# A change to a kernel

A Trainium2 kernel in raw Bass. Each change is traced through the code before it is run; then its result is given, and at the end why.

## The inputs

The reference program's inputs, by name, type and shape:

~~~text
x: float32 [8, 512, 256]
ctx_1024: float32 [8, 512, 256]
g_xattn: float32 [1]
g_ffn: float32 [1]
L0_xattn_Wq: float32 [256, 256]
L0_xattn_bq: float32 [256]
L0_xattn_Wk: float32 [256, 256]
L0_xattn_bk: float32 [256]
L0_xattn_Wv: float32 [256, 256]
L0_xattn_bv: float32 [256]
L0_xattn_Wo: float32 [256, 256]
L0_xattn_bo: float32 [256]
L0_ffn_gate_w: float32 [8, 256]
L0_ffn_gate_b: float32 [8]
L0_ffn_expert_w: float32 [8, 256, 256]
L0_ffn_expert_b: float32 [8, 256]
~~~

## The kernel

This version passes the check below. Parts that the changes do not touch are left out, as marked.

~~~python
from contextlib import ExitStack
import concourse.bass as bass
from concourse import mybir
F32 = mybir.dt.float32
F16 = mybir.dt.float16
ALU = mybir.AluOpType
ACT = mybir.ActivationFunctionType
AX = mybir.AxisListType
P = 128
BLK = 64
EPS = 1e-5
WS = 64.0
MASKED = -61440.0
ONEHOT = 32768.0
def flamingo_layer(nc, x, ctx_in, g_xattn, g_ffn, Wq, bq, Wk, bk, Wv, bv, Wo, bo,
                   gate_w, gate_b, expert_w, expert_b, out):
    B, S, D = x.shape
    E = gate_w.shape[0]
    H = 16
    DK = D // H
    TP = S // P
    KC = D // P
    HH = H // KC
    NB = S // BLK
    V1 = DK + 1
    NEB = E * D // 512
    QS = WS * DK ** -0.5
    SC = WS * WS
    KW = BLK + S
    assert D == 2 * P and S == 4 * P and DK == 16 and E == 8 and P == 2 * BLK
    with ExitStack() as stack:
        def sb(name, shape, dt=F32):
            return stack.enter_context(nc.sbuf_tensor(name, shape, dt))
        def sem(name):
            return stack.enter_context(nc.semaphore(name))
# ... lines 36 to 41 left out
        acc = sb("acc", [P, TP, D])
# ... lines 43 to 45 left out
        y2T = sb("y2T", [P, 2, KC, S], F16)
        qs = sb("qs", [P, 2, KC, S], F16)
        ks = sb("ks", [P, 2, KC, S], F16)
        q_op = sb("q_op", [P, H, S], F16)
        k_op = sb("k_op", [P, H * 2 * KW], F16)
        vv = sb("vv", [P, 2, 2, TP, H, V1], F16)
        pf = sb("pf", [P, 2, 2 * 512])
        pr = sb("pr", [P, 3, 2, 2 * 512], F16)
        mx = sb("mx", [P, TP, H])
        mxT = sb("mxT", [H, 2, S], F16)
# ... lines 56 to 60 left out
        eT = sb("eT", [P, 2, KC, E * D], F16)
# ... lines 62 to 65 left out
        ident = sb("ident", [P, P])
# ... lines 67 to 101 left out
        gs = sb("gs", [P, TP, E])
        g3 = sb("g3", [P, TP, 3 * E], F16)
        g3T = sb("g3T", [3 * E, S], F16)
        free = sb("free", [P, 4])
        ps = stack.enter_context(nc.psum_tensor("ps", [P, 8, 512], F32))
# ... lines 107 to 116 left out
        s_q, s_k, s_v = sem("q_product"), sem("k_product"), sem("v_product")
        s_qh, s_ql, s_kh, s_kl = sem("q_hi"), sem("q_lo"), sem("k_hi"), sem("k_lo")
        s_vh, s_vl = sem("v_hi"), sem("v_lo")
        n_st, n_v2, n_mr = sem("stacked"), sem("v_shifted"), sem("max_rows")
        s_sc, s_mx = sem("scores"), sem("maxima")
        s_mt, s_mh, s_ml = sem("max_transposed"), sem("max_hi"), sem("max_lo")
        s_st, s_ph, s_pf, s_pl = sem("scores_t"), sem("probs_hi"), sem("probs"), sem("probs_lo")
        s_av, s_a = sem("av_product"), sem("att_done")
        s_at, s_ah, s_al = sem("att_transposed"), sem("attT_hi"), sem("attT_lo")
        s_wo, s_x1 = sem("wo_product"), sem("x1_done")
        s_mv2, s_y2 = sem("stats2"), sem("y2_done")
        s_yt, s_yh, s_yl = sem("y2_transposed"), sem("y2T_hi"), sem("y2T_lo")
        s_lg, s_ls, s_ex, s_geq, s_cmp = (
            sem("logits"), sem("logits_less_max"), sem("gate_exp"), sem("experts_equal"), sem("experts_compared"))
        s_g, s_gT, s_gc = sem("gates_done"), sem("gates_transposed"), sem("gatesT_copied")
        s_b, s_ac = sem("bias_product"), sem("acc_started")
        s_mo = sem("expert_product")
        s_mb = sem("expert_bank_free")
        s_fin, n_out = sem("out_final"), sem("stored")
        c_st1, c_st2, s_rd = sem("vector_stats1"), sem("vector_stats2"), sem("vector_denominators")
        c_gate = sem("vector_gate_chain")
        c_ln1, c_ln2, c_cmp, c_fin = sem("pool_norm1"), sem("pool_norm2"), sem("pool_compare"), sem("pool_final")
        def after(eng, s, value):
            if not (isinstance(value, int) and value <= 0):
                eng.wait_ge(s, value)
        tmp = e_in[:, :, :, :].rearrange("p (u b) q d -> p u b (q d)", u=2)
        def tok(t, i):
            return t.rearrange("b (c p) d -> b p c d", p=P)[i]
        def window(h, b):
            at = (2 * h + b % 2) * KW + b * BLK
            return k_op[:, at:at + 2 * BLK]
        def q_block(h, b):
            return q_op[:, h, b * BLK:(b + 1) * BLK]
        WQ, WK, WV, WO = range(4)
        FIRST_BANKS = (4, 5, 6, 7)
        PASSES = [(0, 0), (0, 1), (1, 0)]
        NPREP = 4 + KC * NEB + 1
        N_POOL_CONSTS = 15
        block = stack.enter_context(nc.Block())
        @block.sync
        def _(sp):
# ... lines 158 to 169 left out
            def load_next(i):
                sp.wait_ge(s_res, i + 1)
                sp.dma_start(x_in[:], tok(x, i + 1)).then_inc(n_x, 16)
                sp.wait_ge(s_ct, KC * (i + 1))
                sp.dma_start(c_in[:], tok(ctx_in, i + 1)).then_inc(n_ctx, 16)
# ... lines 175 to 192 left out
            def shift_v(i):
                sp.wait_ge(s_vl, 2 * (i + 1))
                sp.dma_start(vv[BLK:P, :, 0, :, :, :], vv[0:BLK, :, 1, :, :, :]).then_inc(n_v2, 16)
                sp.dma_start(vv[0:BLK, :, 0, 1:TP, :, :], vv[BLK:P, :, 1, 0:TP - 1, :, :]).then_inc(n_v2, 16)
            def max_rows(i):
                sp.wait_ge(s_ml, i + 1)
                for part in range(2):
                    r = 3 * DK + part
                    sp.dma_start(q_op[r:r + 1, :, :], mxT[:, part, :]).then_inc(n_mr, 16)
            def store(j, t):
                sp.wait_ge(s_fin, TP * j + t + 3)
                sp.dma_start(tok(out, j)[:, t, :], acc[:, t, :]).then_inc(n_out, 16)
            def batch(i, experts, more):
                if more:
                    load_next(i)
                max_rows(i)
                if experts:
                    store(i - 1, 0)
                    store(i - 1, 1)
                if more:
                    stack_k(i + 1)
                    stack_q(i + 1)
                if experts:
                    store(i - 1, 2)
                if more:
                    shift_v(i + 1)
                if experts:
                    store(i - 1, 3)
# ... lines 221 to 225 left out
                batch(i, True, True)
            batch(B - 1, True, False)
            for t in range(TP):
                store(B - 1, t)
            sp.wait_ge(n_out, 16 * TP * B + 16)
        @block.tensor
        def _(pe):
# ... lines 233 to 239 left out
            def transpose(bank, src, k, done):
                for t in range(TP):
                    mm = pe.transpose(ps[:, bank, t * P:(t + 1) * P], src[:, t, k * P:(k + 1) * P], ident[:, :])
                mm.then_inc(done, 1)
            def y1_transposes(i, k):
                pe.wait_ge(s_y1, TP * (i + 1))
                transpose(6 + k, y1, k, s_xt)
            def ctx_transposes(i):
                pe.wait_ge(n_ctx, 16 * (i + 1))
                for k in range(KC):
                    transpose(4 + k, c_in, k, s_ct)
# ... lines 251 to 258 left out
            def project_qk(i):
                pe.wait_ge(s_cl, KC * (i + 1))
                for j in range(KC):
                    project(4, WK, cT, j, s_k)
                pe.wait_ge(s_xl, KC * (i + 1))
                for j in range(KC):
                    project(6, WQ, y1T, j, s_q)
            def by_token(bank, src, w, done):
                for t in range(TP):
                    n = 0
                    for k in range(KC):
                        for a, b in PASSES:
                            mm = pe.matmul(ps[:, bank + t // 2, (t % 2) * D:(t % 2 + 1) * D],
                                           src[:, a, k, t * P:(t + 1) * P], wT[:, b, w, k, :],
                                           start=n == 0, stop=n == 5)
                            n += 1
                    if t % 2:
                        mm.then_inc(done, 1)
            def project_v(i):
                pe.wait_ge(s_ql, KC * (i + 1))
                by_token(6, cT, WV, s_v)
            def gates_transposed(j):
                pe.wait_ge(s_g, j + 1)
                for t in range(TP):
                    mm = pe.transpose(ps[0:3 * E, 2, :].bitcast(F16)[:, t * P:(t + 1) * P], g3[:, t, :], ident16[:, :])
                mm.then_inc(s_gT, 1)
            def gate_bias(j):
                pe.wait_ge(s_gc, j + 1)
                for t in range(TP):
                    mm = pe.matmul(ps[:, 3 - t // 2, (t % 2) * D:(t % 2 + 1) * D], g3T[:, t * P:(t + 1) * P], eb3[:, :],
                                   start=True, stop=True)
                    if t % 2:
                        mm.then_inc(s_b, 1)
            def experts(j, t, banks):
                for e in banks:
                    pe.wait_ge(s_mb, TP * NEB * j + NEB * t + e + 1)
                    m = 0
                    for k in range(KC):
                        for a, w in PASSES:
                            mm = pe.matmul(ps[:, e % 2, :], y2T[:, a, k, t * P:(t + 1) * P],
                                           eT[:, w, k, e * 512:(e + 1) * 512], start=m == 0, stop=m == 5)
                            m += 1
                    mm.then_inc(s_mo, 1)
            def first_pass(i, g):
                c, hq = divmod(g, 4)
                bank = FIRST_BANKS[g % 4]
                if g == 0:
                    pe.wait_ge(n_st, 16 * 13 * (i + 1))
                if g == 2:
                    pe.wait_ge(s_vl, 2 * (i + 1))
                if g >= 4:
                    pe.wait_ge(s_mx, 4 * TP * i + g - 3)
                for hh in range(4):
                    for par in range(2):
                        h, b = 4 * hq + hh, 2 * c + par
                        mm = pe.matmul(ps[BLK * par:BLK * (par + 1), bank, hh * P:(hh + 1) * P],
                                       q_block(h, b), window(h, b), start=True, stop=True)
                mm.then_inc(s_sc, 1)
            def max_transposes(i):
                pe.wait_ge(s_mx, 4 * TP * (i + 1))
                after(pe, s_ac, 2 * i)
                for t in range(TP):
                    mm = pe.transpose(ps[0:H, 2, t * P:(t + 1) * P], mx[:, t, :], ident[:, :])
                mm.then_inc(s_mt, 1)
            def second_pass(i, u):
                c, half = divmod(u, 2)
                if u == 0:
                    pe.wait_ge(n_mr, 32 * (i + 1))
                if u >= 2:
                    pe.wait_ge(s_pf, 2 * TP * i + u - 1)
                for hh in range(HH):
                    for par in range(2):
                        h, b = HH * half + hh, 2 * c + par
                        col = (2 * hh + par) * BLK
                        mm = pe.matmul(ps[:, 2 + 2 * (u % 2) + col // 512, col % 512:col % 512 + BLK],
                                       window(h, b), q_block(h, b), start=True, stop=True)
                mm.then_inc(s_st, 1)
            def values(i, u):
                c, half = divmod(u, 2)
                pe.wait_ge(s_pl, 2 * TP * i + u + 1)
                if u == 0:
                    pe.wait_ge(n_v2, 32 * (i + 1))
                if u >= 2:
                    pe.wait_ge(s_a, 2 * TP * i + u - 1)
                for hh in range(HH):
                    for n, (a, b) in enumerate(PASSES):
                        mm = pe.matmul(ps[:, 6 + half, hh * 2 * V1:(hh + 1) * 2 * V1],
                                       pr[:, u % 3, a, hh * P:(hh + 1) * P], vv[:, b, :, c, HH * half + hh, :],
                                       start=n == 0, stop=n == 2)
                mm.then_inc(s_av, 1)
            def output_projection(i):
                pe.wait_ge(s_al, KC * (i + 1))
                by_token(2, attT, WO, s_wo)
            def gate_logits(i, with_experts):
                pe.wait_ge(s_yl, KC * (i + 1))
                after(pe, s_mb, TP * NEB * i + 1 if with_experts else 0)
                for t in range(TP):
                    n = 0
                    for k in range(KC):
                        for a, w in PASSES:
                            mm = pe.matmul(ps[:, 0, t * E:(t + 1) * E], y2T[:, a, k, t * P:(t + 1) * P],
                                           gwT[:, w, k, :], start=n == 0, stop=n == 5)
                            n += 1
                mm.then_inc(s_lg, 1)
            def batch(i, with_experts, more):
                for g in range(4 if with_experts else 0, 4 * TP):
                    first_pass(i, g)
                    if with_experts:
                        if g in (5, 6, 10, 12):
                            experts(i - 1, 0, [(5, 6, 10, 12).index(g)])
                        if g == 7:
                            gates_transposed(i - 1)
                        if g == 9:
                            gate_bias(i - 1)
                        if g == 14:
                            experts(i - 1, 1, [0])
                max_transposes(i)
                if with_experts:
                    experts(i - 1, 1, [1, 2, 3])
                second_pass(i, 0)
                second_pass(i, 1)
                for u in range(2 * TP):
                    if with_experts and u % 2 == 0:
                        experts(i - 1, 2, [u // 2])
                    if u + 2 < 2 * TP:
                        second_pass(i, u + 2)
                    if with_experts and u == 2 * TP - 1:
                        experts(i - 1, 3, [0])
                    values(i, u)
                if more:
                    pe.wait_ge(s_a, 2 * TP * (i + 1) - 1)
                    y1_transposes(i + 1, 0)
                pe.wait_ge(s_a, 2 * TP * (i + 1))
                for k in range(KC):
                    transpose(2 + k, att, k, s_at)
                if more:
                    y1_transposes(i + 1, 1)
                    ctx_transposes(i + 1)
                output_projection(i)
                if more:
                    project_qk(i + 1)
                if with_experts:
                    experts(i - 1, 3, [1, 2, 3])
                pe.wait_ge(s_y2, TP * (i + 1))
                for k in range(KC):
                    transpose(2 + k, y2, k, s_yt)
                if more:
                    project_v(i + 1)
                gate_logits(i, with_experts)
                if more:
                    for g in range(4):
                        first_pass(i + 1, g)
# ... lines 411 to 440 left out
            gates_transposed(B - 1)
            gate_bias(B - 1)
            for t in range(TP):
                experts(B - 1, t, range(NEB))
        @block.scalar
        def _(act):
            def high(dst, src, ready, count, done, scale=1.0, bias=0.0):
                act.wait_ge(ready, count)
                act.activation(dst, src, ACT.Identity, scale=scale, bias=bias).then_inc(done, 1)
# ... lines 450 to 472 left out
            def norm_high(i):
                for k in range(KC):
                    high(y1T[:, 0, k, :], ps[:, 6 + k, :], s_xt, KC * i + k + 1, s_xh)
                for k in range(KC):
                    high(cT[:, 0, k, :], ps[:, 4 + k, :], s_ct, KC * i + k + 1, s_ch)
            def experts(j, t, e):
                act.wait_ge(s_mo, TP * NEB * j + NEB * t + e + 1)
                if e == 0:
                    if t == 0:
                        act.wait_ge(s_g, j + 1)
                    act.wait_ge(s_fin, TP * j + t + 1)
                for q in range(2):
                    a = act.activation(tmp[:, t % 2, e, q * D:(q + 1) * D], ps[:, e % 2, q * D:(q + 1) * D], ACT.Copy,
                                       scale=gs[:, t, 2 * e + q:2 * e + q + 1])
                a.then_inc(s_mb, 1)
            def qk_high(i):
                after(act, n_st, 16 * 13 * i)
                for j in range(KC):
                    high(ks[:, 0, j, :], ps[:, 4 + j, :], s_k, KC * i + j + 1, s_kh, bias=qkbs[:, 1, j:j + 1])
                for j in range(KC):
                    high(qs[:, 0, j, :], ps[:, 6 + j, :], s_q, KC * i + j + 1, s_qh, bias=qkbs[:, 0, j:j + 1])
# ... lines 494 to 498 left out
            def copy_gates(j):
                act.wait_ge(s_gT, j + 1)
                act.activation(g3T[:, :], ps[0:3 * E, 2, :].bitcast(F16)[:, 0:S], ACT.Copy).then_inc(s_gc, 1)
            def batch(i, with_experts, more):
                if with_experts:
                    experts(i - 1, 0, 0)
                    copy_gates(i - 1)
                    for e in range(1, NEB):
                        experts(i - 1, 0, e)
                    experts(i - 1, 1, 0)
                high(mxT[:, 0, :], ps[0:H, 2, :], s_mt, i + 1, s_mh, scale=1.0 / SC)
                if with_experts:
                    for e in range(1, NEB):
                        experts(i - 1, 1, e)
                for u in range(2 * TP):
                    act.wait_ge(s_st, 2 * TP * i + u + 1)
                    if u >= 3:
                        act.wait_ge(s_av, 2 * TP * i + u - 2)
                    src = ps[:, 2 + 2 * (u % 2):4 + 2 * (u % 2), :].rearrange("p b c -> p (b c)")
                    act.activation(pr[:, u % 3, 0, :], src, ACT.Exp, scale=1.0 / SC).then_inc(s_ph, 1)
                    if u >= 2:
                        act.wait_ge(s_pl, 2 * TP * i + u - 1)
                    act.activation(pf[:, u % 2, :], src, ACT.Exp, scale=1.0 / SC).then_inc(s_pf, 1)
                    if with_experts and u % 2 == 1:
                        experts(i - 1, 2, u // 2)
                if with_experts:
                    experts(i - 1, 3, 0)
                for k in range(KC):
                    high(attT[:, 0, k, :], ps[:, 2 + k, :], s_at, KC * i + k + 1, s_ah)
                if more:
                    norm_high(i + 1)
                    qk_high(i + 1)
                if with_experts:
                    for e in range(1, NEB):
                        experts(i - 1, 3, e)
                for k in range(KC):
                    high(y2T[:, 0, k, :], ps[:, 2 + k, :], s_yt, KC * i + k + 1, s_yh)
                if more:
                    v_high(i + 1)
                act.wait_ge(s_ls, i + 1)
                act.activation(ex[:, :, :], ls[:, :, :], ACT.Exp).then_inc(s_ex, 1)
# ... lines 540 to 552 left out
                batch(i, True, True)
            batch(B - 1, True, False)
            copy_gates(B - 1)
            for t in range(TP):
                for e in range(NEB):
                    experts(B - 1, t, e)
        @block.vector
        def _(dve):
            class Chain:
                def __init__(self, s, per):
                    self.s, self.per, self.n = s, per, 0
                def begin(self, i):
                    self.i, self.n = i, 0
# ... lines 566 to 569 left out
                def end(self):
                    assert self.n == self.per, (self.n, self.per)
            gate_chain = Chain(c_gate, 9)
            def low(dst, src, hi, ready, count, done, scale=1.0, bias=None):
                dve.wait_ge(ready, count)
                if bias is not None:
                    dve.scalar_tensor_tensor(dst, src, bias, hi, ALU.add, ALU.subtract).then_inc(done, 1)
                elif scale != 1.0:
                    dve.scalar_tensor_tensor(dst, src, scale, hi, ALU.mult, ALU.subtract).then_inc(done, 1)
                else:
                    dve.tensor_tensor(dst, src, hi, ALU.subtract).then_inc(done, 1)
# ... lines 581 to 591 left out
            def norm_statistics(i):
                dve.wait_ge(n_x, 16 * (i + 1))
                for t in range(TP):
                    a = dve.bn_stats(st1[:, t, :], x_in[:, t, :])
                a.then_inc(c_st1, 1)
                dve.wait_ge(s_pc, 1)
                dve.wait_ge(c_st1, i + 1)
                for t in range(TP):
                    a = dve.bn_aggr(mv1[:, t, :], st1[:, t, :])
                a.then_inc(s_mv1, 1)
            def normalise(src, mv, rs, dst, done):
                for t in range(TP):
                    dve.tensor_scalar(dst[:, t, :], src[:, t, :], mv[:, t, 0:1], rs[:, t:t + 1],
                                      ALU.subtract, ALU.mult).then_inc(done, 1)
            def first_norm(i):
                after(dve, s_xt, KC * i)
                dve.wait_ge(s_rs1, i + 1)
                normalise(x_in, mv1, rs1, y1, s_y1)
            def second_norm(i):
                after(dve, s_yt, KC * i)
                dve.wait_ge(s_rs2, i + 1)
                normalise(res, mv2, rs2, y2, s_y2)
# ... lines 614 to 628 left out
            def maximum(i, g):
                c, hq = divmod(g, 4)
                dve.wait_ge(s_sc, 4 * TP * i + g + 1)
                dve.tensor_reduce(mx[:, c, 4 * hq:4 * hq + 4], ps[:, FIRST_BANKS[g % 4], :].rearrange("p (h k) -> p h k", h=4),
                                  AX.X, ALU.max).then_inc(s_mx, 1)
# ... lines 634 to 666 left out
            def start_acc(j):
                dve.wait_ge(n_out, 16 * TP * j + 16)
                for q in range(2):
                    dve.wait_ge(s_b, 2 * j + q + 1)
                    dve.tensor_tensor(acc[:, 2 * q:2 * q + 2, :].rearrange("p t d -> p (t d)"), ps[:, 3 - q, :],
                                      res[:, 2 * q:2 * q + 2, :].rearrange("p t d -> p (t d)"), ALU.add).then_inc(s_ac, 1)
            def q_low(i):
                for j in range(KC):
                    low(qs[:, 1, j, :], ps[:, 6 + j, :], qs[:, 0, j, :], s_qh, KC * i + j + 1, s_ql,
                        bias=qkbs[:, 0, j:j + 1])
            def k_low(i):
                for j in range(KC):
                    low(ks[:, 1, j, :], ps[:, 4 + j, :], ks[:, 0, j, :], s_kh, KC * i + j + 1, s_kl,
                        bias=qkbs[:, 1, j:j + 1])
# ... lines 681 to 684 left out
            def normalise_att(i, u):
                c, half = divmod(u, 2)
                o = ps[:, 6 + half, 0:HH * 2 * V1].rearrange("p (h r v) -> p h r v", h=HH, r=2)
                dve.wait_ge(s_av, 2 * TP * i + u + 1)
                dve.reciprocal(rden[:, half, :], o[:, :, 1, DK]).then_inc(s_rd, 1)
                dve.wait_ge(s_rd, 2 * TP * i + u + 1)
                for r in range(2):
                    rows = slice(r * BLK, (r + 1) * BLK)
                    a = dve.tensor_tensor(
                        att[rows, c, half * P:(half + 1) * P].rearrange("p (h d) -> p h d", h=HH),
                        o[rows, :, r, 0:DK],
                        rden[rows, half, :].unsqueeze(2).to_broadcast([BLK, HH, DK]), ALU.mult)
                a.then_inc(s_a, 1)
            def batch(i, with_experts, more):
                for g in range(4 if with_experts else 0, 4 * TP):
                    maximum(i, g)
                    if with_experts and g == 11:
                        start_acc(i - 1)
                dve.wait_ge(s_mh, i + 1)
                dve.scalar_tensor_tensor(mxT[:, 1, :], ps[0:H, 2, :], 1.0 / SC, mxT[:, 0, :], ALU.mult,
                                         ALU.subtract).then_inc(s_ml, 1)
                if more:
                    norm_statistics(i + 1)
                    first_norm(i + 1)
                for u in range(2 * TP):
                    if u >= 3:
                        dve.wait_ge(s_av, 2 * TP * i + u - 2)
                    low(pr[:, u % 3, 1, :], pf[:, u % 2, :], pr[:, u % 3, 0, :], s_pf, 2 * TP * i + u + 1, s_pl)
                    if u >= 1:
                        normalise_att(i, u - 1)
                normalise_att(i, 2 * TP - 1)
                for k in range(KC):
                    low(attT[:, 1, k, :], ps[:, 2 + k, :], attT[:, 0, k, :], s_ah, KC * i + k + 1, s_al)
                if more:
                    norm_low(i + 1)
                dve.wait_ge(s_res, i + 1)
                for q in range(2):
                    dve.wait_ge(s_wo, 2 * i + q + 1)
                    r = res[:, 2 * q:2 * q + 2, :].rearrange("p t d -> p (t d)")
                    dve.scalar_tensor_tensor(r, ps[:, 2 + q, :], tg[:, 2:3], r, ALU.mult, ALU.add).then_inc(s_x1, 1)
                second_statistics(i)
                if more:
                    k_low(i + 1)
                second_norm(i)
                if more:
                    q_low(i + 1)
                for k in range(KC):
                    low(y2T[:, 1, k, :], ps[:, 2 + k, :], y2T[:, 0, k, :], s_yh, KC * i + k + 1, s_yl)
                if more:
                    v_low(i + 1)
                gates(i, more)
# ... lines 736 to 784 left out
                batch(i, True, True)
            batch(B - 1, True, False)
            start_acc(B - 1)
        @block.gpsimd
        def _(pool):
            made = [0]
            def const(ins):
                ins.then_inc(s_pc, 1)
                made[0] += 1
                pool.wait_ge(s_pc, made[0])
# ... lines 795 to 815 left out
            pool.wait_ge(s_qz, 1)
            pool.memset(free[:, 0:1], 0.0).then_inc(s_fin, 1)
            pool.memset(free[:, 1:2], 0.0).then_inc(s_fin, 1)
            pool.memset(free[:, 2:3], 0.0).then_inc(s_mb, 1)
            pool.memset(free[:, 3:4], 0.0).then_inc(s_mb, 1)
            assert made[0] == N_POOL_CONSTS, made
            def deviation(i, mv, n, rs, chain, done):
                pool.tensor_tensor(ve[:, n, :], mv[:, :, 1], epst[:, :], ALU.add).then_inc(chain, 1)
                pool.wait_ge(chain, i + 1)
                pool.tensor_tensor(rs[:, :], ve[:, n, :], mhalf[:, :], ALU.pow).then_inc(done, 1)
            def first_norm(i):
                pool.wait_ge(s_mv1, i + 1)
                deviation(i, mv1, 0, rs1, c_ln1, s_rs1)
            def residual(i):
                after(pool, s_ac, 2 * i)
                pool.wait_ge(s_y1, TP * (i + 1))
                pool.tensor_tensor(res[:, :, :], x_in[:, :, :], bot[:, :].unsqueeze(1).to_broadcast([P, TP, D]),
                                   ALU.add).then_inc(s_res, 1)
            def experts(j, t):
                first = 4 * (TP * j + t)
                pool.wait_ge(s_mb, TP * NEB * j + NEB * t + 4)
                pool.tensor_tensor(tmp[:, t % 2, 0, :], tmp[:, t % 2, 0, :], tmp[:, t % 2, 1, :], ALU.add).then_inc(c_fin, 1)
                pool.wait_ge(s_mb, TP * NEB * j + NEB * t + 6)
                pool.tensor_tensor(tmp[:, t % 2, 2, :], tmp[:, t % 2, 2, :], tmp[:, t % 2, 3, :], ALU.add).then_inc(c_fin, 1)
                pool.wait_ge(c_fin, first + 2)
                pool.tensor_tensor(tmp[:, t % 2, 0, :], tmp[:, t % 2, 0, :], tmp[:, t % 2, 2, :], ALU.add).then_inc(c_fin, 1)
                pool.wait_ge(c_fin, first + 3)
                pool.wait_ge(s_ac, 2 * j + t // 2 + 1)
                pool.tensor_tensor(acc[:, t, :], acc[:, t, :], tmp[:, t % 2, 0, 0:D], ALU.add).then_inc(c_fin, 1)
                pool.wait_ge(c_fin, first + 4)
                pool.tensor_tensor(acc[:, t, :], acc[:, t, :], tmp[:, t % 2, 0, D:2 * D], ALU.add).then_inc(s_fin, 1)
            def compare(i):
                pool.wait_ge(s_geq, i + 1)
                pool.tensor_tensor(geq[:, :, :, :].rearrange("p t a b -> p t (a b)"),
                                   geq[:, :, :, :].rearrange("p t a b -> p t (a b)"),
                                   lower[:, :, :].rearrange("p a b -> p (a b)").unsqueeze(1).to_broadcast([P, TP, E * E]),
                                   ALU.mult).then_inc(c_cmp, 1)
                pool.wait_ge(c_cmp, i + 1)
                pool.tensor_tensor(gtw[:, :, :, :], gtw[:, :, :, :], geq[:, :, :, :], ALU.add).then_inc(s_cmp, 1)
            def batch(i, with_experts, more):
                residual(i)
                if with_experts:
                    experts(i - 1, 0)
                if more:
                    first_norm(i + 1)
                if with_experts:
                    experts(i - 1, 1)
                    experts(i - 1, 2)
                pool.wait_ge(s_mv2, i + 1)
                deviation(i, mv2, 1, rs2, c_ln2, s_rs2)
                if with_experts:
                    experts(i - 1, 3)
                compare(i)
# ... lines 869 to 871 left out
            with pool.Fori(1, B - 1) as i:
                batch(i, True, True)
            batch(B - 1, True, False)
            for t in range(TP):
                experts(B - 1, t)
_INS = ['x', 'ctx_1024', 'g_xattn', 'g_ffn', 'L0_xattn_Wq', 'L0_xattn_bq', 'L0_xattn_Wk', 'L0_xattn_bk',
        'L0_xattn_Wv', 'L0_xattn_bv', 'L0_xattn_Wo', 'L0_xattn_bo', 'L0_ffn_gate_w', 'L0_ffn_gate_b',
        'L0_ffn_expert_w', 'L0_ffn_expert_b']
def kernel(**inputs):
# ... lines 881 to 886 left out
    for name in _INS:
        a = _np.ascontiguousarray(inputs[name])
        arrays[f"in_{name}"] = a
        args.append(nc.dram_tensor(f"in_{name}", a.shape, _mybir.dt.from_np(a.dtype), kind="ExternalInput").ap())
    args.append(nc.dram_tensor("out_0", inputs["x"].shape, _mybir.dt.float32, kind="ExternalOutput").ap())
# ... lines 892 to 894 left out
~~~

## The check

Each version is built for the chip and then run in the instruction-level simulator with its race detector on. The run must end, and the outputs must be finite and agree with the reference within bounds. A version can fail by a data race, a semaphore race, a deadlock, NaN or inf, wrong values, a read of memory that it has not written, or a refusal by the build. The simulator fills memory that was never written with NaN and refuses most reads of bytes that still belong to an earlier tile.

## Change 1, to the kernel above

~~~diff
--- before.py
+++ after.py
@@ -117,10 +117,12 @@
         s_q, s_k, s_v = sem("q_product"), sem("k_product"), sem("v_product")
         s_qh, s_ql, s_kh, s_kl = sem("q_hi"), sem("q_lo"), sem("k_hi"), sem("k_lo")
         s_vh, s_vl = sem("v_hi"), sem("v_lo")
-        n_st, n_v2, n_mr = sem("stacked"), sem("v_shifted"), sem("max_rows")
+        n_st, n_v2 = sem("stacked"), sem("v_shifted")
+        n_mr = [sem("max_rows_first"), sem("max_rows_second")]
         s_sc, s_mx = sem("scores"), sem("maxima")
         s_mt, s_mh, s_ml = sem("max_transposed"), sem("max_hi"), sem("max_lo")
-        s_st, s_ph, s_pf, s_pl = sem("scores_t"), sem("probs_hi"), sem("probs"), sem("probs_lo")
+        s_st, s_ph, s_pf = sem("scores_t"), sem("probs_hi"), sem("probs")
+        s_pl = [sem("probs_lo_vector"), sem("probs_lo_pool")]
         s_av, s_a = sem("av_product"), sem("att_done")
         s_at, s_ah, s_al = sem("att_transposed"), sem("attT_hi"), sem("attT_lo")
         s_wo, s_x1 = sem("wo_product"), sem("x1_done")
@@ -131,8 +133,9 @@
         s_g, s_gT, s_gc = sem("gates_done"), sem("gates_transposed"), sem("gatesT_copied")
         s_b, s_ac = sem("bias_product"), sem("acc_started")
         s_mo = sem("expert_product")
-        s_mb = sem("expert_bank_free")
+        s_ma = sem("bank_read")
         s_fin, n_out = sem("out_final"), sem("stored")
+        s_add = sem("vector_added")
         c_st1, c_st2, s_rd = sem("vector_stats1"), sem("vector_stats2"), sem("vector_denominators")
         c_gate = sem("vector_gate_chain")
         c_ln1, c_ln2, c_cmp, c_fin = sem("pool_norm1"), sem("pool_norm2"), sem("pool_compare"), sem("pool_final")
@@ -149,6 +152,7 @@
             return q_op[:, h, b * BLK:(b + 1) * BLK]
         WQ, WK, WV, WO = range(4)
         FIRST_BANKS = (4, 5, 6, 7)
+        MAX_BANKS = (2, 7)
         PASSES = [(0, 0), (0, 1), (1, 0)]
         NPREP = 4 + KC * NEB + 1
         N_POOL_CONSTS = 15
@@ -194,18 +198,23 @@
                 sp.wait_ge(s_vl, 2 * (i + 1))
                 sp.dma_start(vv[BLK:P, :, 0, :, :, :], vv[0:BLK, :, 1, :, :, :]).then_inc(n_v2, 16)
                 sp.dma_start(vv[0:BLK, :, 0, 1:TP, :, :], vv[BLK:P, :, 1, 0:TP - 1, :, :]).then_inc(n_v2, 16)
-            def max_rows(i):
-                sp.wait_ge(s_ml, i + 1)
+            def max_rows(i, half):
+                sp.wait_ge(s_ml, 2 * i + half + 1)
+                cols = slice(half * 2 * P, (half + 1) * 2 * P)
                 for part in range(2):
                     r = 3 * DK + part
-                    sp.dma_start(q_op[r:r + 1, :, :], mxT[:, part, :]).then_inc(n_mr, 16)
+                    sp.dma_start(q_op[r:r + 1, :, cols], mxT[:, part, cols]).then_inc(n_mr[half], 16)
             def store(j, t):
-                sp.wait_ge(s_fin, TP * j + t + 3)
+                if t == 2:
+                    sp.wait_ge(s_add, E * (j + 1))
+                else:
+                    sp.wait_ge(s_fin, 3 * j + (3, 4, 0, 5)[t])
                 sp.dma_start(tok(out, j)[:, t, :], acc[:, t, :]).then_inc(n_out, 16)
             def batch(i, experts, more):
+                max_rows(i, 0)
                 if more:
                     load_next(i)
-                max_rows(i)
+                max_rows(i, 1)
                 if experts:
                     store(i - 1, 0)
                     store(i - 1, 1)
@@ -289,16 +298,20 @@
                                    start=True, stop=True)
                     if t % 2:
                         mm.then_inc(s_b, 1)
-            def experts(j, t, banks):
-                for e in banks:
-                    pe.wait_ge(s_mb, TP * NEB * j + NEB * t + e + 1)
-                    m = 0
-                    for k in range(KC):
-                        for a, w in PASSES:
-                            mm = pe.matmul(ps[:, e % 2, :], y2T[:, a, k, t * P:(t + 1) * P],
-                                           eT[:, w, k, e * 512:(e + 1) * 512], start=m == 0, stop=m == 5)
-                            m += 1
-                    mm.then_inc(s_mo, 1)
+            def experts(j, t, e):
+                if t == 2 and e >= 2:
+                    pe.wait_ge(s_add, E * j + 2 * (e - 1))
+                elif t == 3 and e < 2:
+                    pe.wait_ge(s_add, E * j + 2 * (e + 3))
+                else:
+                    pe.wait_ge(s_ma, 3 * NEB * j + NEB * min(t, 2) + e + 1)
+                m = 0
+                for k in range(KC):
+                    for a, w in PASSES:
+                        mm = pe.matmul(ps[:, e % 2, :], y2T[:, a, k, t * P:(t + 1) * P],
+                                       eT[:, w, k, e * 512:(e + 1) * 512], start=m == 0, stop=m == 5)
+                        m += 1
+                mm.then_inc(s_mo, 1)
             def first_pass(i, g):
                 c, hq = divmod(g, 4)
                 bank = FIRST_BANKS[g % 4]
@@ -314,16 +327,17 @@
                         mm = pe.matmul(ps[BLK * par:BLK * (par + 1), bank, hh * P:(hh + 1) * P],
                                        q_block(h, b), window(h, b), start=True, stop=True)
                 mm.then_inc(s_sc, 1)
-            def max_transposes(i):
-                pe.wait_ge(s_mx, 4 * TP * (i + 1))
-                after(pe, s_ac, 2 * i)
-                for t in range(TP):
-                    mm = pe.transpose(ps[0:H, 2, t * P:(t + 1) * P], mx[:, t, :], ident[:, :])
+            def max_transposes(i, half):
+                pe.wait_ge(s_mx, 4 * TP * i + 2 * TP * (half + 1))
+                if half == 0:
+                    after(pe, s_ac, 2 * i)
+                for t in range(2 * half, 2 * half + 2):
+                    mm = pe.transpose(ps[0:H, MAX_BANKS[half], t * P:(t + 1) * P], mx[:, t, :], ident[:, :])
                 mm.then_inc(s_mt, 1)
             def second_pass(i, u):
                 c, half = divmod(u, 2)
-                if u == 0:
-                    pe.wait_ge(n_mr, 32 * (i + 1))
+                if u % TP == 0:
+                    pe.wait_ge(n_mr[u // TP], 32 * (i + 1))
                 if u >= 2:
                     pe.wait_ge(s_pf, 2 * TP * i + u - 1)
                 for hh in range(HH):
@@ -335,9 +349,11 @@
                 mm.then_inc(s_st, 1)
             def values(i, u):
                 c, half = divmod(u, 2)
-                pe.wait_ge(s_pl, 2 * TP * i + u + 1)
+                pe.wait_ge(s_pl[u % 2], TP * i + u // 2 + 1)
                 if u == 0:
                     pe.wait_ge(n_v2, 32 * (i + 1))
+                if u == 1:
+                    pe.wait_ge(s_ml, 2 * (i + 1))
                 if u >= 2:
                     pe.wait_ge(s_a, 2 * TP * i + u - 1)
                 for hh in range(HH):
@@ -351,7 +367,7 @@
                 by_token(2, attT, WO, s_wo)
             def gate_logits(i, with_experts):
                 pe.wait_ge(s_yl, KC * (i + 1))
-                after(pe, s_mb, TP * NEB * i + 1 if with_experts else 0)
+                after(pe, s_ma, 3 * NEB * i + 1 if with_experts else 0)
                 for t in range(TP):
                     n = 0
                     for k in range(KC):
@@ -361,29 +377,41 @@
                             n += 1
                 mm.then_inc(s_lg, 1)
             def batch(i, with_experts, more):
-                for g in range(4 if with_experts else 0, 4 * TP):
+                def expert(t, e):
+                    if with_experts:
+                        experts(i - 1, t, e)
+                if not with_experts:
+                    for g in range(4):
+                        first_pass(i, g)
+                expert(0, 0)
+                expert(0, 1)
+                for g in range(4, 4 * TP):
                     first_pass(i, g)
-                    if with_experts:
-                        if g in (5, 6, 10, 12):
-                            experts(i - 1, 0, [(5, 6, 10, 12).index(g)])
-                        if g == 7:
-                            gates_transposed(i - 1)
-                        if g == 9:
-                            gate_bias(i - 1)
-                        if g == 14:
-                            experts(i - 1, 1, [0])
-                max_transposes(i)
-                if with_experts:
-                    experts(i - 1, 1, [1, 2, 3])
+                    if g == 5 and with_experts:
+                        gates_transposed(i - 1)
+                    if g == 6:
+                        expert(0, 2)
+                    if g == 7 and with_experts:
+                        gate_bias(i - 1)
+                    if g == 9:
+                        max_transposes(i, 0)
+                        expert(0, 3)
+                    if g == 11:
+                        expert(1, 0)
+                    if g == 13:
+                        expert(1, 1)
                 second_pass(i, 0)
+                expert(1, 2)
+                max_transposes(i, 1)
                 second_pass(i, 1)
+                expert(1, 3)
                 for u in range(2 * TP):
-                    if with_experts and u % 2 == 0:
-                        experts(i - 1, 2, [u // 2])
+                    if u in (0, 1, 3, 4):
+                        expert(2, (0, 1, 3, 4).index(u))
+                    if u >= 6:
+                        expert(3, u - 6)
                     if u + 2 < 2 * TP:
                         second_pass(i, u + 2)
-                    if with_experts and u == 2 * TP - 1:
-                        experts(i - 1, 3, [0])
                     values(i, u)
                 if more:
                     pe.wait_ge(s_a, 2 * TP * (i + 1) - 1)
@@ -397,8 +425,8 @@
                 output_projection(i)
                 if more:
                     project_qk(i + 1)
-                if with_experts:
-                    experts(i - 1, 3, [1, 2, 3])
+                expert(3, 2)
+                expert(3, 3)
                 pe.wait_ge(s_y2, TP * (i + 1))
                 for k in range(KC):
                     transpose(2 + k, y2, k, s_yt)
@@ -441,7 +469,8 @@
             gates_transposed(B - 1)
             gate_bias(B - 1)
             for t in range(TP):
-                experts(B - 1, t, range(NEB))
+                for e in range(NEB):
+                    experts(B - 1, t, e)
         @block.scalar
         def _(act):
             def high(dst, src, ready, count, done, scale=1.0, bias=0.0):
@@ -480,11 +509,11 @@
                 if e == 0:
                     if t == 0:
                         act.wait_ge(s_g, j + 1)
-                    act.wait_ge(s_fin, TP * j + t + 1)
+                    act.wait_ge(s_fin, 3 * j + (2, 1, 0, 3)[t])
                 for q in range(2):
-                    a = act.activation(tmp[:, t % 2, e, q * D:(q + 1) * D], ps[:, e % 2, q * D:(q + 1) * D], ACT.Copy,
+                    a = act.activation(tmp[:, t % 3 % 2, e, q * D:(q + 1) * D], ps[:, e % 2, q * D:(q + 1) * D], ACT.Copy,
                                        scale=gs[:, t, 2 * e + q:2 * e + q + 1])
-                a.then_inc(s_mb, 1)
+                a.then_inc(s_ma, 1)
             def qk_high(i):
                 after(act, n_st, 16 * 13 * i)
                 for j in range(KC):
@@ -499,38 +528,47 @@
             def copy_gates(j):
                 act.wait_ge(s_gT, j + 1)
                 act.activation(g3T[:, :], ps[0:3 * E, 2, :].bitcast(F16)[:, 0:S], ACT.Copy).then_inc(s_gc, 1)
+            def max_high(i, half):
+                cols = slice(half * 2 * P, (half + 1) * 2 * P)
+                high(mxT[:, 0, cols], ps[0:H, MAX_BANKS[half], cols], s_mt, 2 * i + half + 1, s_mh, scale=1.0 / SC)
+            def exponentials(i, u):
+                act.wait_ge(s_st, 2 * TP * i + u + 1)
+                if u >= 3:
+                    act.wait_ge(s_av, 2 * TP * i + u - 2)
+                src = ps[:, 2 + 2 * (u % 2):4 + 2 * (u % 2), :].rearrange("p b c -> p (b c)")
+                act.activation(pr[:, u % 3, 0, :], src, ACT.Exp, scale=1.0 / SC).then_inc(s_ph, 1)
+                if u >= 2:
+                    act.wait_ge(s_pl[u % 2], TP * i + u // 2)
+                act.activation(pf[:, u % 2, :], src, ACT.Exp, scale=1.0 / SC).then_inc(s_pf, 1)
             def batch(i, with_experts, more):
+                def expert(t, e):
+                    if with_experts:
+                        experts(i - 1, t, e)
+                expert(0, 0)
                 if with_experts:
-                    experts(i - 1, 0, 0)
                     copy_gates(i - 1)
-                    for e in range(1, NEB):
-                        experts(i - 1, 0, e)
-                    experts(i - 1, 1, 0)
-                high(mxT[:, 0, :], ps[0:H, 2, :], s_mt, i + 1, s_mh, scale=1.0 / SC)
-                if with_experts:
-                    for e in range(1, NEB):
-                        experts(i - 1, 1, e)
-                for u in range(2 * TP):
-                    act.wait_ge(s_st, 2 * TP * i + u + 1)
-                    if u >= 3:
-                        act.wait_ge(s_av, 2 * TP * i + u - 2)
-                    src = ps[:, 2 + 2 * (u % 2):4 + 2 * (u % 2), :].rearrange("p b c -> p (b c)")
-                    act.activation(pr[:, u % 3, 0, :], src, ACT.Exp, scale=1.0 / SC).then_inc(s_ph, 1)
-                    if u >= 2:
-                        act.wait_ge(s_pl, 2 * TP * i + u - 1)
-                    act.activation(pf[:, u % 2, :], src, ACT.Exp, scale=1.0 / SC).then_inc(s_pf, 1)
-                    if with_experts and u % 2 == 1:
-                        experts(i - 1, 2, u // 2)
-                if with_experts:
-                    experts(i - 1, 3, 0)
+                for e in range(1, 3):
+                    expert(0, e)
+                max_high(i, 0)
+                expert(0, 3)
+                expert(1, 0)
+                expert(1, 1)
+                exponentials(i, 0)
+                expert(1, 2)
+                max_high(i, 1)
+                exponentials(i, 1)
+                expert(1, 3)
+                for u in range(2, 2 * TP):
+                    exponentials(i, u)
+                expert(3, 0)
+                expert(3, 1)
                 for k in range(KC):
                     high(attT[:, 0, k, :], ps[:, 2 + k, :], s_at, KC * i + k + 1, s_ah)
                 if more:
                     norm_high(i + 1)
                     qk_high(i + 1)
-                if with_experts:
-                    for e in range(1, NEB):
-                        experts(i - 1, 3, e)
+                expert(3, 2)
+                expert(3, 3)
                 for k in range(KC):
                     high(y2T[:, 0, k, :], ps[:, 2 + k, :], s_yt, KC * i + k + 1, s_yh)
                 if more:
@@ -553,7 +591,7 @@
                 batch(i, True, True)
             batch(B - 1, True, False)
             copy_gates(B - 1)
-            for t in range(TP):
+            for t in (0, 1, 3):
                 for e in range(NEB):
                     experts(B - 1, t, e)
         @block.vector
@@ -695,23 +733,41 @@
                         o[rows, :, r, 0:DK],
                         rden[rows, half, :].unsqueeze(2).to_broadcast([BLK, HH, DK]), ALU.mult)
                 a.then_inc(s_a, 1)
+            def max_low(i, half):
+                cols = slice(half * 2 * P, (half + 1) * 2 * P)
+                low(mxT[:, 1, cols], ps[0:H, MAX_BANKS[half], cols], mxT[:, 0, cols], s_mh, 2 * i + half + 1, s_ml,
+                    scale=1.0 / SC)
+            def probs_low(i, u):
+                if u >= 3:
+                    dve.wait_ge(s_av, 2 * TP * i + u - 2)
+                low(pr[:, u % 3, 1, :], pf[:, u % 2, :], pr[:, u % 3, 0, :], s_pf, 2 * TP * i + u + 1, s_pl[0])
+            def experts(j, e):
+                dve.wait_ge(s_mo, TP * NEB * j + NEB * 2 + e + 1)
+                for q in range(2):
+                    if e + q:
+                        dve.wait_ge(s_add, E * j + 2 * e + q)
+                    a = dve.scalar_tensor_tensor(acc[:, 2, :], ps[:, e % 2, q * D:(q + 1) * D],
+                                                 gs[:, 2, 2 * e + q:2 * e + q + 1], acc[:, 2, :], ALU.mult, ALU.add)
+                    a.then_inc(s_add, 1)
             def batch(i, with_experts, more):
                 for g in range(4 if with_experts else 0, 4 * TP):
                     maximum(i, g)
-                    if with_experts and g == 11:
+                    if with_experts and g == 7:
                         start_acc(i - 1)
-                dve.wait_ge(s_mh, i + 1)
-                dve.scalar_tensor_tensor(mxT[:, 1, :], ps[0:H, 2, :], 1.0 / SC, mxT[:, 0, :], ALU.mult,
-                                         ALU.subtract).then_inc(s_ml, 1)
-                if more:
-                    norm_statistics(i + 1)
-                    first_norm(i + 1)
+                    if g == 10:
+                        max_low(i, 0)
+                max_low(i, 1)
                 for u in range(2 * TP):
-                    if u >= 3:
-                        dve.wait_ge(s_av, 2 * TP * i + u - 2)
-                    low(pr[:, u % 3, 1, :], pf[:, u % 2, :], pr[:, u % 3, 0, :], s_pf, 2 * TP * i + u + 1, s_pl)
+                    if u % 2 == 0:
+                        probs_low(i, u)
                     if u >= 1:
                         normalise_att(i, u - 1)
+                    if more and u == 0:
+                        norm_statistics(i + 1)
+                    if more and u == 2:
+                        first_norm(i + 1)
+                    if with_experts and u in (1, 2, 4, 5):
+                        experts(i - 1, (1, 2, 4, 5).index(u))
                 normalise_att(i, 2 * TP - 1)
                 for k in range(KC):
                     low(attT[:, 1, k, :], ps[:, 2 + k, :], attT[:, 0, k, :], s_ah, KC * i + k + 1, s_al)
@@ -785,6 +841,8 @@
                 batch(i, True, True)
             batch(B - 1, True, False)
             start_acc(B - 1)
+            for e in range(NEB):
+                experts(B - 1, e)
         @block.gpsimd
         def _(pool):
             made = [0]
@@ -816,8 +874,8 @@
             pool.wait_ge(s_qz, 1)
             pool.memset(free[:, 0:1], 0.0).then_inc(s_fin, 1)
             pool.memset(free[:, 1:2], 0.0).then_inc(s_fin, 1)
-            pool.memset(free[:, 2:3], 0.0).then_inc(s_mb, 1)
-            pool.memset(free[:, 3:4], 0.0).then_inc(s_mb, 1)
+            pool.memset(free[:, 2:3], 0.0).then_inc(s_ma, 1)
+            pool.memset(free[:, 3:4], 0.0).then_inc(s_ma, 1)
             assert made[0] == N_POOL_CONSTS, made
             def deviation(i, mv, n, rs, chain, done):
                 pool.tensor_tensor(ve[:, n, :], mv[:, :, 1], epst[:, :], ALU.add).then_inc(chain, 1)
@@ -831,19 +889,31 @@
                 pool.wait_ge(s_y1, TP * (i + 1))
                 pool.tensor_tensor(res[:, :, :], x_in[:, :, :], bot[:, :].unsqueeze(1).to_broadcast([P, TP, D]),
                                    ALU.add).then_inc(s_res, 1)
-            def experts(j, t):
-                first = 4 * (TP * j + t)
-                pool.wait_ge(s_mb, TP * NEB * j + NEB * t + 4)
-                pool.tensor_tensor(tmp[:, t % 2, 0, :], tmp[:, t % 2, 0, :], tmp[:, t % 2, 1, :], ALU.add).then_inc(c_fin, 1)
-                pool.wait_ge(s_mb, TP * NEB * j + NEB * t + 6)
-                pool.tensor_tensor(tmp[:, t % 2, 2, :], tmp[:, t % 2, 2, :], tmp[:, t % 2, 3, :], ALU.add).then_inc(c_fin, 1)
-                pool.wait_ge(c_fin, first + 2)
-                pool.tensor_tensor(tmp[:, t % 2, 0, :], tmp[:, t % 2, 0, :], tmp[:, t % 2, 2, :], ALU.add).then_inc(c_fin, 1)
-                pool.wait_ge(c_fin, first + 3)
-                pool.wait_ge(s_ac, 2 * j + t // 2 + 1)
-                pool.tensor_tensor(acc[:, t, :], acc[:, t, :], tmp[:, t % 2, 0, 0:D], ALU.add).then_inc(c_fin, 1)
-                pool.wait_ge(c_fin, first + 4)
-                pool.tensor_tensor(acc[:, t, :], acc[:, t, :], tmp[:, t % 2, 0, D:2 * D], ALU.add).then_inc(s_fin, 1)
+            def experts(j, t, steps=range(5)):
+                n, h = (0, 1, 0, 2)[t], t % 3 % 2
+                first, read = 12 * j + 4 * n, 3 * NEB * j + NEB * n
+                for step in steps:
+                    if step == 0:
+                        pool.wait_ge(s_ma, read + 4)
+                        pool.tensor_tensor(tmp[:, h, 0, :], tmp[:, h, 0, :], tmp[:, h, 1, :], ALU.add).then_inc(c_fin, 1)
+                    if step == 1:
+                        pool.wait_ge(s_ma, read + 6)
+                        pool.tensor_tensor(tmp[:, h, 2, :], tmp[:, h, 2, :], tmp[:, h, 3, :], ALU.add).then_inc(c_fin, 1)
+                    if step == 2:
+                        pool.wait_ge(c_fin, first + 2)
+                        pool.tensor_tensor(tmp[:, h, 0, :], tmp[:, h, 0, :], tmp[:, h, 2, :], ALU.add).then_inc(c_fin, 1)
+                    if step == 3:
+                        pool.wait_ge(c_fin, first + 3)
+                        pool.wait_ge(s_ac, 2 * j + t // 2 + 1)
+                        pool.tensor_tensor(acc[:, t, :], acc[:, t, :], tmp[:, h, 0, 0:D], ALU.add).then_inc(c_fin, 1)
+                    if step == 4:
+                        pool.wait_ge(c_fin, first + 4)
+                        pool.tensor_tensor(acc[:, t, :], acc[:, t, :], tmp[:, h, 0, D:2 * D], ALU.add).then_inc(s_fin, 1)
+            def probs_low(i, u):
+                if u >= 3:
+                    pool.wait_ge(s_av, 2 * TP * i + u - 2)
+                pool.wait_ge(s_pf, 2 * TP * i + u + 1)
+                pool.tensor_tensor(pr[:, u % 3, 1, :], pf[:, 1, :], pr[:, u % 3, 0, :], ALU.subtract).then_inc(s_pl[1], 1)
             def compare(i):
                 pool.wait_ge(s_geq, i + 1)
                 pool.tensor_tensor(geq[:, :, :, :].rearrange("p t a b -> p t (a b)"),
@@ -858,9 +928,10 @@
                     experts(i - 1, 0)
                 if more:
                     first_norm(i + 1)
-                if with_experts:
-                    experts(i - 1, 1)
-                    experts(i - 1, 2)
+                for u in range(1, 2 * TP, 2):
+                    probs_low(i, u)
+                    if with_experts and u < 6:
+                        experts(i - 1, 1, ([0], [1, 2], [3, 4])[u // 2])
                 pool.wait_ge(s_mv2, i + 1)
                 deviation(i, mv2, 1, rs2, c_ln2, s_rs2)
                 if with_experts:
@@ -872,7 +943,7 @@
             with pool.Fori(1, B - 1) as i:
                 batch(i, True, True)
             batch(B - 1, True, False)
-            for t in range(TP):
+            for t in (0, 1, 3):
                 experts(B - 1, t)
 _INS = ['x', 'ctx_1024', 'g_xattn', 'g_ffn', 'L0_xattn_Wq', 'L0_xattn_bq', 'L0_xattn_Wk', 'L0_xattn_bk',
         'L0_xattn_Wv', 'L0_xattn_bv', 'L0_xattn_Wo', 'L0_xattn_bo', 'L0_ffn_gate_w', 'L0_ffn_gate_b',
~~~

### Trace

1. Diff, in order:
 - Semaphores: n_mr and s_pl become pairs, s_mb becomes s_ma, s_add is new. MAX_BANKS = (2, 7).
 - SP: max_rows goes in halves of 256 columns of mxT and q_op, one before load_next. store(t=2) waits on s_add, the others on s_fin with 3 per batch.
 - PE: experts takes a single e with three kinds of wait. max_transposes is halved over banks 2 and 7. second_pass waits n_mr[u // 4], values waits s_pl[u % 2] and s_ml, gate_logits waits s_ma.
 - PE batch: experts(i-1,0,0) and (0,1) go ahead of first_pass 4; most of the other products, gates_transposed, gate_bias and the transposes move.
 - ACT: experts for t = 0, 1, 3 with tmp half t % 3 % 2; max_high, exponentials, new order.
 - DVE: max_low in halves, probs_low for even u, experts for t = 2 straight from PSUM into acc, the norms moved into the u loop.
 - Pool: experts in five steps for t = 0, 1, 3; probs_low for odd u.

2. Max rows. Half 0 needs s_mx 16i+8, which is maxima g = 0..7, hence mx[:, 0:2]. The DMA into q_op columns 0..255 may run while first_pass 11..15 reads. Those have c = 2, 3, so b = 4..7 and columns 256..511: disjoint. second_pass u = 0..3 reads b = 0..3 and waits n_mr[0]; u = 4 waits n_mr[1]. Each semaphore gets 32 per batch and is waited at 32(i+1), so no partial count can meet it. Closed.

3. Banks 2 and 7. gate_bias at g = 7 leaves banks 3 and 2 to start_acc. max_transposes half 0 waits s_ac 2i, which start_acc(i-1) completes. Bank 2 then goes to max_high, max_low (s_ml 2i+1), the DMA, n_mr[0], and only then second_pass 0. Half 1 uses bank 7 after s_mx 16(i+1); values(i,1) overwrites bank 7 after `pe.wait_ge(s_ml, 2 * (i + 1))`. values(i,0) uses bank 6, whose maxima are all done. second_pass 1 uses banks 4 and 5 after that same s_mx wait. Closed.

4. Expert counts, j = i-1. s_ma starts at 2 and gains 12 per batch. Product (0,0) waits 12j+1, so 12j-1 reads: the last included is index 12j-2, (3,2) of the previous batch, also bank 0. (0,2) waits 12j+3, so one read of this batch, (0,0). (2,0) waits 12j+9, 12j+7 reads, ending with (1,2). (2,1) waits 12j+10, through (1,3). (2,2) waits s_add 8j+2, both halves of e = 0. (3,0) waits 8j+6, e = 2; (3,1) waits 8j+8. (3,2) waits s_ma 12j+11, 12j+9 reads, including (3,0). All the reads by the expert stages are covered.

5. tmp and acc. Halves are 0, 1, 0 for t = 0, 1, 3. ACT waits s_fin 3j+2 (previous t = 3 done), 3j+1 (previous t = 1 done), 3j+3 (this t = 0 done). Pool's n = 0, 1, 2 gives c_fin bases 12j, 12j+4, 12j+8. Stores wait 3j+3, 3j+4, s_add 8j+8 and 3j+5. DVE's chain on acc[:, 2] waits s_add 8j+2e+q; its first step follows s_mo from PE, and PE passed s_ac in max_transposes. scalar_tensor_tensor has one PSUM input, gs is a [P,1] scalar. Closed.

6. Probabilities. pf slot 1 is always odd u, so Pool's `pf[:, 1, :]` fits; both inputs and the output are SBUF, which Pool may touch. exponentials(u) waits s_pl[u % 2] at 4i + u//2, the release of u-2. pr slots turn over behind s_av. values waits the matching s_pl. Closed.

7. Deadlock? Pool reaches probs_low(1) after first_norm(i+1), which needs s_mv1 from norm_statistics at DVE u = 0; that needs x_in, loaded after max_rows(i,0) and s_res. residual needs s_ac 2i, given at g = 7. No edge leads back. DVE e = 0 at u = 1 needs PE product (2,0), issued at PE u = 0 after ACT read (1,2), which ACT does after exponentials(0). PE (3,0) at u = 6 needs DVE e = 2 at u = 4, behind normalise_att(3), whose values(3) PE issued at u = 3. PE (3,1) needs e = 3 at DVE u = 5, behind normalise_att(4), fed by values(4). No cycle appears.

8. Bank 0 has another user: gate_logits writes `ps[:, 0, t * E:(t + 1) * E]` and increments s_lg. Who reads it, and does the moved (0,0) wait for that reader? The body of gates is left out, but ACT takes its exponential from `ls` after s_ls, named logits_less_max, and DVE calls `gates(i, more)` after v_low; so DVE reads the logits in bank 0 after s_lg.

9. Before the change, experts(i-1,0,0) came after first_pass(i,5), whose `pe.wait_ge(s_mx, 4 * TP * i + g - 3)` asks for 16i+2. The with_experts maxima loop starts at g = 4, so maxima 0..3 of batch i come from code at the end of the previous DVE batch, about the gates chain. That wait on DVE held bank 0 back.

10. After the change, take i = 1, j = 0. PE runs, at the end of batch 0, project_v(1), gate_logits(0), first_pass(1, 0..3), then `expert(0, 0)`. The waits crossed after gate_logits: n_st 16*13*2 at g = 0, s_vl 4 at g = 2, s_ma 1 at (0,0). n_st counts DMAs of stacked q and k. s_vl comes from v_low(1), which DVE issues before gates(0). s_ma is 2 from Pool's memsets. None follows DVE's read of the logits.

11. Could another edge help? For g = 0..3 first_pass has no s_mx wait. s_g is waited by ACT before its read and by PE only in gates_transposed at g = 5, both after the product has been issued. The first s_mx wait is now first_pass(4), behind both early products. For i = 2, s_ma 13 means 11 reads of batch 0's 12, again only ACT reads; gate_logits had waited the same value. So the 512-column matmul with start may write ps[:, 0, :] while DVE is still reading ps[:, 0, 0:32], in every batch with experts before the last tail. The Trainium skill's PSUM page says TensorE writing and VectorE reading one bank and quadrant at once raises PSUM_COLLISION, with no arbitration. (0,1) uses bank 1, which has no logits.

12. The tail is ordered: gates_transposed(B-1) waits s_g before the products.

13. Forecast. The counts and the half-by-half maxima hold, and no cycle was found. The one fault is the missing order between DVE's logits read and the early product in bank 0. A race detector sees it irrespective of timing, unless an unseen line after first_pass(i+1, 3) holds PE. A data race is expected first; wrong gates would be its consequence.

Verdict before the run: it fails with a data race (chance of passing: 10 in 100).

### Result

The version failed with a data race.

~~~text
PsumBankConflict: PSUM bank conflict (core 0): PE WRITE(ps) and the earlier DVE READ(ps) both use PSUM bank 0, partitions 0-31, and nothing orders them: the earlier instruction is DVE instruction #143 and engine PE is only synchronized with DVE instructions through #142.
Prior Instruction I-3420 : DVE TensorScalarPtr wait:S[logits]>=1 out=[dt.float32@lg_set:[[32, 128], [1, 32]]] in=[dt.float32@ps_set:[[4096, 128], [1, 32]], 0.015625, dt.float32@gb_b_set:[[8, 128], [0, 4], [1, 8]]] op0=AluOpType.mult reverse0=False op1=AluOpType.add reverse1=False apply_transpose=False is_tensor_scalar_addr=False is_scalar_tensor_tensor=True is_tensor_tensor_scan=False negate_second_output=False  update:S[vector_gate_chain]++1
Current Instruction I-1065 :  PE Matmult wait:S[bank_read]>=R[PE_tmp_1062] out=[dt.float32@ps_set:[[4096, 128], [1, 512]]] in=[dt.float16@eT_set:[[8192, 128], [1, 512]], dt.float16@y2T_set:[[2048, 128], [1, 128]]] start_tensor_calc=True stop_tensor_calc=False tile_size=(128, 128) tile_position=(0, 0) 
~~~

## Trying a fix

Step 11 found this: PE I-1065, behind only bank_read (`s_ma`), writes bank 0 unordered with DVE #143, I-3420, reading logits. PE needs `s_ls`, likely raised after that read. The DVE tail likewise lacks an `s_ac` wait between `start_acc(B - 1)` and its first read of `acc`.

~~~diff
--- before.py
+++ after.py
@@ -305,4 +305,6 @@
                     pe.wait_ge(s_add, E * j + 2 * (e + 3))
                 else:
+                    if t == 0 and e == 0:
+                        pe.wait_ge(s_ls, j + 1)
                     pe.wait_ge(s_ma, 3 * NEB * j + NEB * min(t, 2) + e + 1)
                 m = 0
@@ -747,4 +749,6 @@
                     if e + q:
                         dve.wait_ge(s_add, E * j + 2 * e + q)
+                    else:
+                        dve.wait_ge(s_ac, 2 * (j + 1))
                     a = dve.scalar_tensor_tensor(acc[:, 2, :], ps[:, e % 2, q * D:(q + 1) * D],
                                                  gs[:, 2, 2 * e + q:2 * e + q + 1], acc[:, 2, :], ALU.mult, ALU.add)
~~~

ACT already waits `s_ls` at i + 1, so PE's j + 1 names the same batch. `project_v`, `gate_logits` and first passes 0..3 are issued before the new wait, so DVE can still reach its gates chain. The `s_ac` count is two per batch, already issued by `start_acc`. The remaining risk is the left-out body of `gates`, where `s_ls` must follow the logits read, and a further race that the early stop hid. Chance of passing: 82 in 100.

The patched version passed the check.

The run confirms that the two waits together pass; it was not made on a chip. It does not test the `s_ac` hunk alone, so that second race remains unproven. The `s_ls` wait cures the reported order, though its place in the left-out `gates` was inferred. It gives up any overlap of the first expert product with DVE's gate work up to `s_ls`. In the tail, `s_g` already orders that product.

## Why change 1 failed

The rule comes from the Trainium skill's PSUM page and the message: a TensorE write and a VectorE read of one bank and quadrant must be ordered, whichever columns they touch. Before the change the product came after `first_pass(i, 5)`, whose `s_mx` wait of 16i+2 likely stood behind the read; the body of `gates` is left out.

The likely second fault has its own rule: the VectorE page says that the pipeline drain between two VectorE instructions does not make a read safe after a write. A wait is needed before `acc[:, 2, :]` is read back. In the loop PE's `s_ac` wait reached DVE through `s_mo`; the tail lacks it.

If the bank accesses overlap on a chip, the PSUM page gives a collision error and mostly wrong data in the read. The logits could also be overwritten before they are read (not run).

The trace in hindsight. Steps 8, 10 and 11 decided it and hold. Step 5 is false for the tail: "PE passed s_ac in max_transposes". The last `max_transposes` of half 0 waits `s_ac` 2(B-1), while `start_acc(B - 1)` raises it to 2B. The waits on the tail's path to `s_mo` do not include that write of `acc`: a likely second race, which no run showed by itself. So step 13's "The one fault" is likely false too. The patched version closes it with `dve.wait_ge(s_ac, 2 * (j + 1))`. Steps 8 and 9 rested on the left-out `gates`; the first result settles the read, but not where the early maxima stand.

To carry over. When a matmul is moved ahead of other work on PE, list every earlier access to its PSUM bank by another engine, those outside its own stage included, and find a wait for each that PE still passes first. Check a tail copy of a loop body separately for the waits the loop supplied.
